# A change to a kernel

A Trainium2 kernel in Tile. Each change is traced through the code before it is run; then its result is given, and at the end why.

## The inputs

The reference program's inputs, by name, type and shape:

~~~text
x: float32 [4096, 512]
adj: int32 [4096, 4096]
L0_gnn_W: float32 [8, 512, 64]
L0_gnn_a: float32 [8, 128, 1]
L1_gnn_W1: float32 [8, 512, 64]
L1_gnn_a1: float32 [8, 128]
L1_gnn_Wo: float32 [512, 512]
L1_gnn_ao: float32 [1024]
L1_gnn_lin1_w: float32 [512, 1024]
L1_gnn_lin1_b: float32 [1024]
L1_gnn_lin2_w: float32 [1024, 512]
L1_gnn_lin2_b: float32 [512]
~~~

## The kernel

This version passes the check below. Parts that the changes do not touch are left out, as marked.

~~~python
import heapq
import math
from contextlib import ExitStack
import concourse.bass as bass
import concourse.tile as tile
from concourse import mybir
from concourse.bass import ts
from concourse.masks import make_identity
from concourse._compat import with_exitstack
F32 = mybir.dt.float32
BF16 = mybir.dt.bfloat16
I32 = mybir.dt.int32
# ... lines 13 to 17 left out
PSUM = bass.MemoryType.PSUM
DRAM = bass.MemoryType.DRAM
P = 128
N = 4096
F = 512
NT = N // P
NB = 512
NBLK = N // NB
NJ = NB // P
FC = F // P
# ... lines 28 to 31 left out
HF = F // 2
# ... lines 33 to 35 left out
HS = 8
# ... lines 37 to 62 left out
class Part:
    def __init__(self, t):
# ... lines 65 to 96 left out
        assert self.off > 0 and self.chunks[0] + self.chunks[1] >= self.n
    def units(self):
# ... lines 99 to 101 left out
        for _ in range(steps - 1):
            assert a + size <= self.off and b - size >= self.chunks[0]
            out.append(([(a, size), (b - size, size)], list(range(size)), list(range(size, 2 * size))))
            a, b = a + size, b - size
        assert b - a <= GC
# ... lines 107 to 120 left out
def dense_path(
# ... lines 122 to 132 left out
    lin1_w: bass.AP,
    lin1_b: bass.AP,
    lin2_w: bass.AP,
    lin2_b: bass.AP,
    out: bass.AP,
):
    nc = tc.nc
    st0 = Stage("l0", 8, 64, dest_first=False)
# ... lines 141 to 151 left out
    mask_t_d = dram.tile([NBLK, P, NT, NB], I8, name="mask_t_d")
    x1_d = dram.tile([N, F], F32, name="x1_d")
    for st in (st0, st1, st2):
        hs = st.heads
        st.h_d = dram.tile([N, hs * st.width], F32, name=f"h_{st.name}")
        st.d_row = dram.tile([hs * NT, P], F32, name=f"drow_{st.name}")
        st.u_row = dram.tile([hs * NT, P], F32, name=f"urow_{st.name}")
        st.v_row = dram.tile([hs * NT, P], F32, name=f"vrow_{st.name}")
        st.s = const.tile([P, hs, NT], F32, name=f"s_{st.name}")
        st.d = const.tile([P, hs, NT], F32, name=f"d_{st.name}")
        st.d2 = const.tile([P, hs, NT], F32, name=f"d2_{st.name}")
# ... lines 163 to 165 left out
    def load_projection(pool, st, w, a):
# ... lines 167 to 171 left out
        with tc.tile_pool(name=f"wload_{st.name}", bufs=2) as wp:
# ... lines 173 to 181 left out
    def project(sb, ps, st, proj, src, t):
# ... lines 183 to 188 left out
        nc.scalar.copy(xt, pt)
        ph = ps.tile([P, hs, dm], F32, name="ph")
        for c in range(FC):
            nc.tensor.matmul(ph, xt[:, c, :], w_sb[:, c], start=(c == 0), stop=(c == FC - 1))
# ... lines 193 to 198 left out
        nc.scalar.copy(h_sb[:, :, :dm], ph)
# ... lines 200 to 212 left out
    def row_shifts(st, first):
        hs = st.heads
        with tc.tile_pool(name=f"mx_{st.name}", bufs=1) as big, tc.tile_pool(
            name=f"mx2_{st.name}", bufs=2
        ) as sb, tc.tile_pool(name=f"mxp_{st.name}", bufs=2, space=PSUM) as ps:
# ... lines 218 to 277 left out
    def load_mask(pool, stage, b, first):
        tiles = []
        for g in range(NT // MG):
            mk = pool.tile([P, MG, NB], I8, name="mkt", bufs=6 if first else 5)
            if first:
                half = MG // 2
                for i in range(2):
                    lo = g * MG + i * half
                    raw = stage.tile([P, half, NB], I32, name="rawt")
                    nc.sync.dma_start(
                        raw,
                        adj_t[lo * P : (lo + half) * P, ts(b, NB)].rearrange(
# ... lines 290 to 300 left out
    def weights(sb, st, masks, h, b):
        ub = sb.tile([P, NB], F32, name="ub")
        nc.sync.dma_start(ub, row_of(st.u_row, h, b * NB, NB))
        vb = sb.tile([P, NB], F32, name="vb")
        nc.sync.dma_start(vb, row_of(st.v_row, h, b * NB, NB))
        for c in range(0, NT, G):
            lg = sb.tile([P, G, NB], F32, name="lg")
            for i in range(G):
                low = sb.tile([P, NB], F32, name="low")
# ... lines 310 to 315 left out
            pw = sb.tile([P, G, NB], F32, name="pw")
            nc.scalar.activation(pw, lg, AF.Exp)
            yield c, pw
    def elu(sb, t):
        ex = sb.tile([P, F], F32, name="ex")
# ... lines 321 to 336 left out
    def heads_attention(st, first, nxt, proj_of, finish):
        hs, dm, w = st.heads, st.dim, st.width
        with ExitStack() as pools:
            big = pools.enter_context(tc.tile_pool(name=f"big_{st.name}", bufs=1))
            proj = load_projection(big, nxt, *proj_of)
# ... lines 342 to 344 left out
            ps = pools.enter_context(tc.tile_pool(name=f"ps_{st.name}", bufs=1, space=PSUM))
            hsb = load_h(big, st)
            cs = column_sums(big, ps, st, hsb).rearrange("p (h w) -> p h w", h=hs)
            for b in range(NBLK):
                masks = load_mask(sb, sb, b, first)
                num = big.tile([P, NJ, hs, w], F32, name="num")
                for h in range(hs):
                    acc = pacc.tile([w, NB], F32, name="acc")
# ... lines 353 to 361 left out
                    ot = sb.tile([w, NB], F32, name="ot")
                    nc.scalar.copy(ot, acc)
# ... lines 364 to 366 left out
                    nc.scalar.copy(num[:, :, h, :], po[:, :, :w])
                o = big.tile([P, NJ, F], F32, name="o")
# ... lines 369 to 383 left out
                for j in range(NJ):
                    project(sb, ps, nxt, proj, o[:, j, :], b * NJ + j)
    def finish0(sb, o, b):
        for j in range(NJ):
            xr = sb.tile([P, F], F32, name="xr")
            nc.sync.dma_start(xr, x[ts(b * NJ + j, P), :])
            nc.gpsimd.tensor_add(o[:, j, :], o[:, j, :], xr)
        tiles = [o[:, j, :] for j in range(NJ)]
        layernorm(sb, tiles, tiles)
        for j in range(NJ):
            nc.sync.dma_start(x1_d[ts(b * NJ + j, P), :], tiles[j])
    def finish1(sb, o, b):
        for j in range(NJ):
            elu(sb, o[:, j, :])
    with tc.tile_pool(name="pre1", bufs=1) as big, tc.tile_pool(name="pre", bufs=3) as sb, \
            tc.tile_pool(name="prep", bufs=2, space=PSUM) as ps:
        proj = load_projection(big, st0, w0, a0)
        for t in range(NT):
            xr = sb.tile([P, F], F32, name="xr")
            nc.sync.dma_start(xr, x[ts(t, P), :])
            project(sb, ps, st0, proj, xr, t)
    row_shifts(st0, first=True)
    heads_attention(st0, True, st1, (w1, a1), finish0)
    row_shifts(st1, first=False)
    heads_attention(st1, False, st2, (wo, ao), finish1)
    st = st2
    row_shifts(st, first=False)
    with tc.tile_pool(name="big_l2", bufs=1) as big, tc.tile_pool(name="sb_l2", bufs=2) as sb, \
            tc.tile_pool(name="wk_l2", bufs=2) as wk, \
            tc.tile_pool(name="acc_l2", bufs=1, space=PSUM) as pacc, \
            tc.tile_pool(name="ps_l2", bufs=1, space=PSUM) as ps:
        hsb = load_h(big, st)
        l1w = big.tile([P, FC, HID], F32, name="l1w")
        nc.sync.dma_start(l1w, lin1_w.rearrange("(c p) o -> p c o", p=P))
        l2w = big.tile([P, HC, F], F32, name="l2w")
        nc.sync.dma_start(l2w, lin2_w.rearrange("(c p) o -> p c o", p=P))
        l1b_r = big.tile([HC, P], F32, name="l1b_r")
        nc.sync.dma_start(l1b_r, lin1_b.rearrange("(c p) -> c p", p=P))
        l1b = big.tile([P, HC], F32, name="l1b")
        pb = ps.tile([P, HC], F32, name="pc")
        nc.tensor.transpose(pb, l1b_r, ident[:HC, :HC])
        nc.vector.tensor_copy(l1b, pb)
        l2b = big.tile([P, F], F32, name="l2b")
        nc.sync.dma_start(l2b, lin2_b.partition_broadcast(P))
        pcs = ps.tile([P, FC], F32, name="p1")
        for c in range(FC):
            for k in range(NT):
                nc.tensor.matmul(
                    pcs[:, c : c + 1], hsb[:, k, ts(c, P)], ones[:, :1],
                    start=(k == 0), stop=(k == NT - 1),
                )
        cs = big.tile([P, FC], F32, name="cs")
        nc.vector.tensor_copy(cs, pcs)
        for b in range(NBLK):
            masks = load_mask(sb, None, b, False)
            acc = [pacc.tile([P, NB], F32, name=f"acc{c}") for c in range(FC)]
            total = sb.tile([P, G, NB], F32, name="total")
            for k, pw in weights(wk, st, masks, 0, b):
                for i in range(G):
                    for c in range(FC):
# ... lines 444 to 451 left out
            den = pacc.tile([P, NB], F32, name="den")
            for i in range(G):
                nc.tensor.matmul(den, ones, total[:, i, :], start=(i == 0), stop=(i == G - 1))
            none = sb.tile([P, NB], F32, name="none")
            nc.vector.tensor_scalar(none, den, 0.5, None, op0=OP.is_lt)
            rd = sb.tile([P, NB], F32, name="rd")
            nc.vector.scalar_tensor_tensor(rd, none, float(N), den, op0=OP.mult, op1=OP.add)
            nc.vector.reciprocal(rd, rd)
            ht = big.tile([P, FC, NB], F32, tag="ht", name="ht")
# ... lines 461 to 467 left out
            hid = big.tile([P, HC, NB], F32, name="hid")
            for k in range(HC):
                p1 = ps.tile([P, NB], F32, name="p1")
                for c in range(FC):
                    nc.tensor.matmul(
                        p1, l1w[:, c, ts(k, P)], ht[:, c, :], start=(c == 0), stop=(c == FC - 1)
                    )
                nc.scalar.activation(hid[:, k, :], p1, AF.Relu, bias=l1b[:, k : k + 1])
            y = big.tile([P, NJ, F], F32, tag="ht", name="y")
            for j in range(NJ):
                xr = sb.tile([P, F], F32, name="xr")
                nc.sync.dma_start(xr, x1_d[ts(b * NJ + j, P), :])
                nc.gpsimd.tensor_add(xr, xr, l2b)
                p2 = ps.tile([P, F], F32, name="pc")
                for k in range(HC):
                    nc.tensor.matmul(
                        p2, hid[:, k, ts(j, P)], l2w[:, k, :], start=(k == 0), stop=(k == HC - 1)
# ... lines 485 to 491 left out
def sparse_path(
# ... lines 493 to 504 left out
    lin1_w: bass.AP,
    lin1_b: bass.AP,
    lin2_w: bass.AP,
    lin2_b: bass.AP,
    out: bass.AP,
):
    nc = tc.nc
    pts = parts()
    for n, p in enumerate(pts):
        p.first = sum(q.n for q in pts[:n])
        p.at = sum(q.blocks for q in pts[:n])
# ... lines 516 to 552 left out
    class Stage2:
        def __init__(self, name, heads, dim, dest_first):
            self.name, self.heads, self.dim, self.dest_first = name, heads, dim, dest_first
            self.row = F + heads if heads > 1 else F + 2
            self.part = HF + heads // 2
            self.wide = HF + heads
            self.table = dram.tile([N + 1, self.row], F32, name=f"table_{name}")
# ... lines 560 to 564 left out
    st0 = Stage2("t0", 8, 64, dest_first=False)
    st1 = Stage2("t1", 8, 64, dest_first=True)
    st2 = Stage2("t2", 1, 512, dest_first=True)
    x1_d = dram.tile([N, F], F32, name="sx1_d")
# ... lines 569 to 573 left out
    def load_projection(pool, sb, st, w, a):
        hs, dm = st.heads, st.dim
        st.w = pool.tile([P, FC, 2, st.wide], F32, name=f"sw_{st.name}")
# ... lines 577 to 597 left out
        def sums(side, c, prod):
            d = (side == 1) == st.dest_first
            if hs > 1:
                nc.vector.tensor_reduce(
                    by_head(st.w[:, c])[:, :, :, dm] if d else st.w[:, c, :, st.part :],
# ... lines 603 to 612 left out
    def turn_in(sb, ps, st, src, t):
        pt = ps.tile([P, FC, P], F32, name="pt", tag="ph")
# ... lines 615 to 622 left out
    def project_half(ps, st, columns, j, n=P):
        ph = ps.tile([P, st.wide], F32, name="ph")
        for c in range(FC):
            nc.tensor.matmul(ph[:n], columns(c), st.w[:, c, j], start=(c == 0), stop=(c == FC - 1))
        return ph
    def project_in(ps, st, columns, n=P):
        return [project_half(ps, st, columns, j, n) for j in range(2)]
    def part_out(st, hrow, ph, j, t, n=P):
        hs = st.heads
        part = HF + hs // 2 if hs > 1 else HF + j
        at = j * st.part if hs > 1 else 1 + j * HF
        nc.scalar.copy(hrow[:n, at : at + part], ph[:n, :part])
        if t < NT:
            m = hs // 2 if hs > 1 else 1 - j
            if m:
                nc.scalar.copy(st.s[:, t, j * m : (j + 1) * m], ph[:, st.wide - m :])
    def project_out(sb, st, halves, t, n=P):
        hs = st.heads
        hrow = sb.tile([P, F + HS], F32, name="hrow")[:n, : st.row]
        if hs == 1:
            nc.scalar.copy(hrow[:, 0:1], ones[:n])
        for j, ph in enumerate(halves):
            part = HF + hs // 2 if hs > 1 else HF + j
            at = j * st.part if hs > 1 else 1 + j * HF
            nc.scalar.copy(hrow[:, at : at + part], ph[:n, :part])
        nc.sync.dma_start(st.table[t * P : t * P + n, :], hrow)
        st.hrow = hrow
        if t < NT:
            for j, ph in enumerate(halves):
                m = hs // 2 if hs > 1 else 1 - j
                if m:
                    nc.scalar.copy(st.s[:, t, j * m : (j + 1) * m], ph[:, st.wide - m :])
    def split_s(sb, st, lo, n):
        shape = [P, n, 2, st.heads]
        s2 = sb.tile([P, 8, 2, HS], F32, name="s2")[:, :n, :, : st.heads]
        nc.vector.tensor_tensor(
            s2,
            st.s[:, lo : lo + n, None, :].to_broadcast(shape),
            half[:, None, :, None].to_broadcast(shape),
            op=OP.mult,
        )
        part = st.s3[:, lo : lo + n]
        nc.vector.tensor_copy(part[:, :, :, 0, :], s2)
        nc.vector.tensor_sub(s2, s2, part[:, :, :, 0, :])
        nc.vector.tensor_copy(part[:, :, :, 1, :], s2)
        nc.vector.tensor_sub(part[:, :, :, 2, :], s2, part[:, :, :, 1, :])
    def row_of_s(diag, ps, st):
        per = min(st.heads, 4)
        for lo in range(0, st.heads, per):
            for h in range(per):
                nc.scalar.activation(diag[:, lo + h], ident, AF.Copy, scale=st.s[:, 0, lo + h : lo + h + 1])
# ... lines 674 to 686 stand in the diff
            if lo < hi:
                nc.vector.tensor_reduce(rest[:, i], st.xparts[:, :, lo:hi], AX.X, OP.add)
            else:
                nc.vector.memset(rest[:, i], 0.0)
        nc.vector.tensor_add(rest[:, 0], rest[:, 0], rest[:, 1])
        nc.vector.tensor_scalar_mul(rest[:, 0], rest[:, 0], 1.0 / N)
        halves = project_in(ps, st, lambda c: rest[:, 0, c : c + 1], 1)
        mrow = pool.tile([1, F + HS], F32, name="mrow")[:, : st.row]
        if st.heads == 1:
            nc.scalar.copy(mrow[:, 0:1], ones[:1])
        for j, ph in enumerate(halves):
            part = HF + st.heads // 2 if st.heads > 1 else HF + j
            at = j * st.part if st.heads > 1 else 1 + j * HF
            nc.scalar.copy(mrow[:, at : at + part], ph[:1, :part])
        return mrow
    def finish_mean(ps, st, mrow):
        lo = 0 if st.heads > 1 else 1
        mid = st.row // 2
        for a, b in ((lo, mid), (mid, st.row)):
            pm = ps.tile([P, st.wide], F32, name="ph")
            nc.tensor.matmul(pm[:1, : b - a], share, st.hrow[:, a:b], start=True, stop=True)
            nc.vector.tensor_add(mrow[:, a:b], mrow[:, a:b], pm[:1, : b - a])
        nc.sync.dma_start(st.table[N : N + 1, :], mrow)
    def edge_constants(big):
# ... lines 711 to 736 left out
        before = big.tile([P, P], F32, name="before")
# ... lines 738 to 742 left out
        after = big.tile([P, P], F32, name="after")
# ... lines 744 to 749 left out
        for i, (key, value) in enumerate((
# ... lines 751 to 754 left out
        def by_parts(name, of, rows=slice(0, P), rest=None):
            out_ = big.tile([P, len(pts)], F32, name=name)
            if rest is not None:
# ... lines 758 to 770 left out
        rooms = {
            "n": by_parts("room_n", lambda p: 2 * p.chunks[0] * P),
            "all": by_parts("room", lambda p: p.n * P),
# ... lines 774 to 776 left out
    class Clock:
        def __init__(self):
            self.now, self.due, self.count, self.spare, self.idle = 0.0, [], 0, 0.0, []
        def later(self, delay, fn, *args):
            self.count += 1
            heapq.heappush(self.due, (self.now + delay, self.count, fn, args))
        def tick(self, cost):
            end = self.now + cost
            self.spare = min(self.spare + 1.5 * cost, 4.0)
            while True:
                if self.due and self.due[0][0] <= end:
                    at, _, fn, args = heapq.heappop(self.due)
                    self.now = max(self.now, at)
                    fn(*args)
                elif self.idle and self.spare > 0 and self.idle[0][0] <= end:
                    at, cost_, fn, args = self.idle.pop(0)
                    self.now = max(self.now, at)
# ... lines 794 to 797 left out
            self.now = end
    def find_edges(big, sb, ps, pk, constants, clock, between):
        frac, places, iota_e, iota_k, row1, own_b, before, values, mids, ends_at, rooms = constants
# ... lines 801 to 809 left out
        heavy = [v for v, p in enumerate(pts) if p.t < 8]
        light = [v for v, p in reversed(list(enumerate(pts))) if p.t >= 8]
# ... lines 812 to 815 left out
        assert sorted(turns_) == list(range(nv))
        tiles = []
# ... lines 818 to 840 left out
        def fill(i):
# ... lines 842 to 845 left out
            for j in [a] + list(range((a // KW + 1) * KW, b, KW)):
                e, w = min(b, (j // KW + 1) * KW), j // KW
                out_ = key[:, j - w0_ : e - w0_]
                ways = [(half_b, sgs[pts[v].t, 0]), (ident_b, sgs[pts[v].t, 1])]
                for i_, (of, sg) in enumerate(ways):
                    nc.tensor.matmul(out_, of, sg[:, j % HW : j % HW + e - j], start=(i_ == 0), stop=False)
                nc.tensor.matmul(out_, places[:, w], frac[:, j % KW : j % KW + e - j], start=False, stop=True)
            clock.spare -= 1.29 * (b - a) / 1024
        def front(v, lst):
# ... lines 855 to 885 left out
            clock.later(2.2, middle, v, qs, lim, off)
        def middle(v, qs, lim, off):
            if comparing:
                return clock.later(0.3, middle, v, qs, lim, off)
# ... lines 890 to 894 left out
            clock.spare -= 0.3
# ... lines 896 to 906 left out
            nc.scalar.copy(rhs[:, :, : k + 1], q2)
# ... lines 908 to 910 left out
            def compare():
                nc.vector.tensor_scalar(here, far, lim[:, 1:2], None, op0=OP.is_lt)
                comparing.remove(v)
                for lo in range(0, p.n, per):
                    clock.later(0.5 + 1e-3 * wide, queue, v, rhs, rest, lo, per)
                yield 0.07 + wide / 960
            clock.later(1.0 + 1e-3 * wide, side.insert, 0, compare())
        waiting, using, side, comparing = [], [], [], []
# ... lines 919 to 923 left out
        def back(v, rhs, rest, lo, per):
# ... lines 925 to 932 left out
            for block, groups, chunks in blocks_in(p, lo, m):
                for of, w in ((rhs, k + 2), (rest, k + 1)):
                    if last:
                        nc.tensor.matmul(*last, start=False, stop=False)
                    clock.spare -= 0.11
# ... lines 938 to 940 left out
            nc.scalar.copy(nl[:, cs], pl[:, :, k + 1])
            clock.later(1.6, pick, v, lo, per, pl)
        def settle(lo, hi):
            if lo == hi:
                return
            assert found.issuperset(range(lo, hi))
# ... lines 947 to 964 left out
        def picks(v, lo, per, pl):
# ... lines 966 to 980 left out
            if waiting:
                clock.later(0.4, back, *waiting.pop(0))
# ... lines 983 to 986 left out
        def step():
            one = side.pop(0)
            cost = next(one, None)
            if cost is not None:
                side.append(one)
                clock.tick(cost)
# ... lines 993 to 1034 left out
        for g, (v, _, a, _) in enumerate(windows):
# ... lines 1036 to 1061 left out
        for n, v in enumerate(turns_):
# ... lines 1063 to 1068 left out
            for cost in maxima(v, cand):
                clock.tick(cost)
# ... lines 1071 to 1074 left out
        while side or clock.due or clock.idle:
            if side:
                step()
            else:
                clock.spare = 1.0
                clock.tick(0.5)
        settle_all()
        assert settled[0] == settled[1]
# ... lines 1083 to 1091 left out
        nc.vector.tensor_tensor(full, pt[:1], rooms["all"][:1], op=OP.is_gt)
# ... lines 1093 to 1095 left out
    def doubt(sb, st):
        rd = st.rd.rearrange("p t h -> p (t h)")
        ok = sb.tile([P, F], F32, name="ex")[:, : NT * st.heads]
# ... lines 1099 to 1103 left out
    def blocks_in(p, lo, m):
        out = []
        for i in range(p.blocks):
            mine = [(g, c - lo) for g, c in enumerate((i, p.off + i)) if i < p.chunks[g] and lo <= c < lo + m]
            if len(mine) == 2:
                out.append((i, slice(0, 2), slice(mine[0][1], mine[1][1] + 1, p.off)))
            elif mine:
# ... lines 1111 to 1113 left out
    class Unit:
# ... lines 1115 to 1119 left out
        def cut(self, m):
            (first, n), = self.runs
            one = Unit(self.t, [(first, m)], [[k for k in slots if k < m] for slots in self.slots])
            two = Unit(self.t, [(first + m, n - m)], [[k - m for k in slots if k >= m] for slots in self.slots])
            one.first, two.last = self.first, self.last
            return [one, two]
# ... lines 1126 to 1134 left out
    def units_of(order):
        units = []
        for t in order:
            if t == 0:
                steps = math.ceil(NT / GC)
                cuts = [NT * i // steps for i in range(steps + 1)]
                units += [Whole(a, b) for a, b in zip(cuts, cuts[1:])]
                continue
            own = [
                Unit(t, [(p.first + i, n) for i, n in runs], slots)
                for p in pts if p.t == t for runs, *slots in p.units()
            ]
            own[0].first = own[-1].last = True
            units += own
        return units
# ... lines 1150 to 1152 left out
    class Attention:
        def __init__(self, st, gp, wk, pacc, ps, sb=None):
            self.st, self.gp, self.wk, self.pacc, self.ps, self.sb = st, gp, wk, pacc, ps, sb
            self.s, self.ls, self.acc, self.seen = {}, {}, {}, {}
        def gather(self, u):
            u.g = self.gp()
            if u.t == 0:
                nc.gpsimd.dma_start(
                    u.g[:, : u.n, : self.st.row],
# ... lines 1162 to 1164 left out
            for k, c in enumerate(u.chunks):
                nc.gpsimd.indirect_dma_start(
                    out=u.g[:, k, : self.st.row],
# ... lines 1168 to 1173 left out
        def spread(self, t):
# ... lines 1175 to 1200 left out
            for cut in cuts[:-1]:
                collect(*scores(*cut))
# ... lines 1203 to 1210 left out
        def spread_all(self, both, turns):
            st = self.st
            for i, some in enumerate(turns):
                lo, hi = some[0].first, some[-1].first + some[-1].n
                pss = self.ps.tile([P, F], F32, name="pss", tag=("px", "py")[i])[:, : 3 * (hi - lo)]
# ... lines 1216 to 1235 left out
        def scores(self, u):
# ... lines 1237 to 1241 left out
            d = by_head(u.g[:, : u.n])[:, :, :, DM] if hs > 1 else u.g[:, : u.n, F + 1 : self.st.row]
# ... lines 1243 to 1260 left out
        def weights_of_first(self, u):
            d = u.g[:, : u.n, F + 1]
# ... lines 1263 to 1270 left out
        def add_first(self, u):
            if u.first:
                self.acc[0] = self.pacc.tile([P, 2, F], F32, name="acc")
            for k in range(u.n):
                for j, (a, b) in enumerate(((0, HF + 1), (HF + 1, F + 1))):
# ... lines 1276 to 1282 left out
        def scale(self, u):
# ... lines 1284 to 1290 left out
            node = {k: nl[:, c : c + 1] for k, c in enumerate(u.chunks)}
            seen, left = self.seen[u.t]
            todo, at = [], 0
            for g, slots in enumerate(u.slots):
                of_g = iota_n[:, g * HN : (g + 1) * HN]
                if hs > 1 and slots:
                    k, n_ = slots[0], len(slots)
                    c = u.chunks[k]
                    assert u.chunks[k : k + n_] == list(range(c, c + n_))
# ... lines 1300 to 1306 left out
                for i, k in enumerate(slots):
# ... lines 1308 to 1320 left out
        def sum(self, u):
# ... lines 1322 to 1324 left out
            if u.first:
                self.acc[u.t] = self.pacc.tile([P, 2, F], F32, name="acc")
            acc, part = self.acc[u.t], self.st.part
            if hs > 1:
                halves = u.g[:, :n].rearrange("p n (j w) -> p (n j) w", j=2)
                ways = [(acc[:, j, :part], lambda k, j=j: halves[:, 2 * k + j]) for j in range(2)]
            else:
                ways = [
                    (acc[:, 0, : HF + 1], lambda k: u.g[:, k, : HF + 1]),
                    (acc[:, 1, 1 : HF + 1], lambda k: u.g[:, k, HF + 1 : F + 1]),
                ]
            for m in sorted({x[0] for x in todo}):
                for out_, rows in ways:
# ... lines 1338 to 1342 left out
        def inverse(self, sb, t):
            rd = self.st.rd[:, t]
            if self.st.heads > 1:
                nc.vector.reciprocal(
                    rd.rearrange("p (j h) -> p j h", j=2), by_head(self.acc[t][:, :, : self.st.part])[:, :, :, DM]
# ... lines 1348 to 1350 left out
        def normal(self, sb, t, o=None):
            if o is None:
                o = sb.tile([P, F], F32, name="o")
            acc, rd = self.acc.pop(t), self.st.rd[:, t]
            if self.st.heads > 1:
                shape = [P, 2, HS // 2, DM]
                nc.vector.tensor_tensor(
                    o.rearrange("p (j h w) -> p j h w", j=2, w=DM),
                    by_head(acc[:, :, : self.st.part])[:, :, :, :DM],
# ... lines 1360 to 1367 left out
    class First:
        def __init__(self, at, sb, pacc, turns):
            self.at, self.st, self.sb, self.pacc, self.turns = at, at.st, sb, pacc, turns
            self.total = sb.tile([P, 2, at.st.part], F32, name="total0", bufs=1)
# ... lines 1372 to 1374 left out
        def ask(self):
            while self.asked < min(self.summed + DW, NT):
                rows = self.rows[self.asked] = self.sb.tile([P, F + HS], F32, name="rows0", bufs=DW)
# ... lines 1378 to 1380 left out
        def make(self, step=0):
# ... lines 1382 to 1388 left out
            d8 = self.sb.tile([P, HS], F32, name="d8", bufs=2)
            w = self.w[b] = self.sb.tile([P, HS, P], F32, name="w0", bufs=DW)
            nc.scalar.activation(d8, d, AF.Copy, scale=0.8)
            nc.scalar.activation(d, d, AF.Exp, scale=0.2)
            for h in range(HS):
                nc.scalar.activation(w[:, h], self.st.s_row[:, h], AF.Exp, scale=0.8, bias=d8[:, h : h + 1])
            for h in range(HS):
                nc.scalar.activation(rows[:, h, :DM], rows[:, h, :DM], AF.Copy, scale=rows[:, h, DM : DM + 1])
        def sort_out(self):
# ... lines 1398 to 1402 left out
            nc.vector.scalar_tensor_tensor(
                w, w, 1.0, mask0[:, self.turns[b], None, :].to_broadcast([P, HS, P]), op0=OP.max, op1=OP.mult
            )
        def add(self, n):
            acc = self.acc = self.pacc.tile([P, 2, F], F32, name="acc")
            lo, hi = self.summed, min(self.summed + n, self.sorted)
            self.summed = hi
            for b in range(lo, hi):
                rows, w = self.rows.pop(b), self.w.pop(b)
                for j in range(2):
                    for k in range(HS // 2):
                        h = j * HS // 2 + k
                        nc.tensor.matmul(
                            acc[:, j, k * HD : (k + 1) * HD], w[:, h], rows[:, h * HD : (h + 1) * HD],
                            start=(b == lo and k == 0), stop=(b == hi - 1 and k == HS // 2 - 1),
# ... lines 1418 to 1420 left out
        def take(self):
            if self.acc is None:
                return
            part = self.acc[:, :, : self.st.part]
            if self.begun:
                nc.vector.tensor_copy(self.total, part)
            else:
                nc.vector.tensor_add(self.total, self.total, part)
# ... lines 1429 to 1431 left out
    def elu(sb, o):
        ex = sb.tile([P, F], F32, name="ex")
        nc.scalar.activation(ex, o, AF.Relu, scale=-1.0)
        nc.scalar.activation(ex, ex, AF.Exp, scale=-1.0)
        return lambda: nc.vector.scalar_tensor_tensor(o, ex, -1.0, o, op0=OP.add, op1=OP.max)
    def layernorm(sb, y):
        bs = sb.tile([P, 6], F32, name="bs")
        nc.vector.bn_stats(bs, y)
        mv = sb.tile([P, 2], F32, name="mv")
        nc.vector.bn_aggr(mv, bs)
        rs = sb.tile([P, 2], F32, name="rstd")
        lg, r = rs[:, 0:1], rs[:, 1:2]
        nc.scalar.activation(lg, mv[:, 1:2], AF.Ln, bias=eps)
        nc.scalar.activation(r, lg, AF.Exp, scale=-0.5)
        def rest():
            nc.vector.scalar_tensor_tensor(lg, mv[:, 1:2], EPS, r, op0=OP.add, op1=OP.mult)
            nc.vector.scalar_tensor_tensor(lg, lg, -0.5, r, op0=OP.mult, op1=OP.mult)
            nc.vector.scalar_tensor_tensor(r, lg, 1.5, r, op0=OP.add, op1=OP.mult)
            nc.vector.tensor_scalar(y, y, mv[:, 0:1], r, op0=OP.subtract, op1=OP.mult)
        return rest
    def heads_layer(gp, wk, sb, pp, st, nxt, fetch, finish, clear):
        many = [t for i in range(8) for t in (2 + i, NT // 2 - i)][: NT // 2 - 1]
        order = [t for pair in zip(range(NT - 1, NT // 2, -1), many) for t in pair] + [1]
# ... lines 1455 to 1460 stand in the diff
                tc.tile_pool(name=f"hq_{st.name}", bufs=2, space=PSUM, reuse_waits="tile") as ps, \
                tc.manual_schedule():
            at = Attention(st, gp, wk, pacc, one, whole)
# ... lines 1464 to 1471 stand in the diff
                at.gather(u)
            for t in order[:2]:
                extra[t] = fetch(t)
            for _ in range(DW):
                first.make()
                first.sort_out()
            first.add(DW)
            first.take()
            for t in order[:2]:
                at.spread(t)()
            at.weights(units[0])
            def divide_first():
                at.inverse(sb, 0)
                o = at.normal(sb, 0, spare())
                finish(o, 0, extra.pop(0))()
                return norm, 0, o, lambda: None
            def spare():
                return first.sb.tile([P, F + HS], F32, name="rows0", bufs=DW)[:, :F]
            def divide(t):
                at.inverse(sb, t)
                o = at.normal(sb, t)
                return norm, t, o, finish(o, t, extra.pop(t))
            def norm(t, o, rest):
                rest()
                xt = turn_in(pp, ps, nxt, o, t)
                return project, t, xt
            def project(t, xt):
                return rows, t, project_in(ps, nxt, lambda c: xt[:, c, :])
            def rows(t, halves):
                project_out(pp, nxt, halves, t)
                out_.add(t)
                if t == 0:
                    return row, 0
                lo, n = next((lo, n) for lo, n in groups if lo <= t < lo + n)
                return (split, lo, n) if out_.issuperset(range(lo, lo + n)) else None
            def row(t):
                row_of_s(first.sb.tile([P, HS, P], F32, name="w0", bufs=DW), ps, nxt)
            def split(lo, n):
                split_s(pp, nxt, lo, n)
            def run(of):
                mine = [way for way in ways if way[0] is of]
                for way in ([w for w in mine if w[1] != 0] or mine)[:1]:
                    ways.remove(way)
                    nxt_ = of(*way[1:])
                    if nxt_:
                        ways.append(nxt_)
            ways, out_, resting = [], set(), None
            for i, u in enumerate(units):
                pos = order.index(u.t)
                spread = None
# ... lines 1522 to 1527 stand in the diff
                if i > 0:
                    first.make(i)
                held = None
                at.scale(u)
                first.take()
                if taken:
                    first.add(DB)
                    held = divide(order[pos - 1]) if pos > 0 else None
                    if first.summed == NT:
                        extra[0] = fetch(0, spare())
                        resting = i + 2
# ... lines 1539 to 1553 stand in the diff
                elif u.first and pos > 0:
                    ways.append((divide, order[pos - 1]))
                    run(divide)
                if i == resting:
# ... lines 1558 to 1565 stand in the diff
                    if of is rows and len(out_) == NT:
                        finish_mean(ps, nxt, mrow)
    late = layers.enter_context(tc.tile_pool(name="late", bufs=1, side="right"))
    st0.s_row = st1.s_row = late.tile([P, HS, P], F32, name="s_row")
    with ExitStack() as pools:
        big = pools.enter_context(tc.tile_pool(name="eb", bufs=1))
        sb = pools.enter_context(tc.tile_pool(name="es", bufs=2))
        ps = pools.enter_context(tc.tile_pool(name="ep", bufs=1, space=PSUM))
        pp = pools.enter_context(tc.tile_pool(name="eq", bufs=2, space=PSUM))
        pk = pools.enter_context(tc.tile_pool(name="ek", bufs=2, space=PSUM))
        constants = edge_constants(big)
        clock = Clock()
        xsum = big.tile([P, F], F32, name="xsum")
        def weigh(steps, gap, lag):
            for i, make in enumerate(steps):
                clock.later(i * gap, lambda make=make: clock.later(lag, make()))
        xrs = {}
        def ask0(t):
            if t < NT:
                xrs[t] = sb.tile([P, F], F32, name="xr")
                nc.sync.dma_start(xrs[t], x[ts(t, P), :])
        def turn0(t):
            xr = xrs.pop(t)
            pt = pp.tile([P, FC, P], F32, name="pt", tag="ph")
            for c in range(FC):
                nc.tensor.transpose(pt[:, c, :], xr[:, ts(c, P)], ident)
            xt = sb.tile([P, FC, P], F32, name="xt")
# ... lines 1593 to 1602 stand in the diff
            if j == 0:
                clock.idle.append((clock.now + 0.5, 1.95, half0, (t, xt, 1)))
        def out0(t, ph, j):
            if j == 0:
                clock.hrow = sb.tile([P, F + HS], F32, name="hrow")
            part_out(st0, clock.hrow, ph, j, t)
            if j == 0:
                return
            nc.sync.dma_start(st0.table[ts(t, P), :], clock.hrow)
            if t % 8 == 7:
                clock.later(0.5, split_s, sb, st0, t - 7, 8)
# ... lines 1614 to 1620 stand in the diff
            raw = sb.tile([P, 8, P], I32, name="raw0", bufs=1)
            nc.sync.dma_start(raw, adj_t[c * 8 * P : (c + 1) * 8 * P, 0:P].rearrange("(c p) n -> p c n", p=P))
            clock.later(4.0, lambda: nc.vector.tensor_scalar(mask0[:, ts(c, 8)], raw, 0.5, None, op0=OP.is_gt))
        def between(n):
            if n in (6, 9, 12, 15):
                mask_of_0((n - 6) // 3)
            if n < 0:
                clock.later(5.0, weigh, load_projection(big, sb, st0, w0, a0), 1.4, 2.8)
                clock.later(12.0, ask0, 0)
                clock.later(12.0, ask0, 1)
                clock.idle.append((clock.now + 18.0, 0.95, turn0, (0,)))
            if n == 14:
                steps = load_projection(late, sb, st1, w1, a1)
                clock.later(20.0, weigh, steps, 4.0, 3.0)
            if n == 22:
                steps = load_projection(late, sb, st2, wo, ao)
                clock.later(20.0, weigh, steps, 4.0, 3.0)
        find_edges(big, sb, ps, pk, constants, clock, between)
    keep = ctx.enter_context(tc.tile_pool(name="lk", bufs=GT, reuse_waits="tile"))
    wk = ctx.enter_context(tc.tile_pool(name="lw", bufs=3, reuse_waits="tile"))
    sb = ctx.enter_context(tc.tile_pool(name="ls", bufs=2, reuse_waits="tile"))
    pp = layers.enter_context(tc.tile_pool(name="lp", bufs=2, side="right", reuse_waits="tile"))
    more = layers.enter_context(tc.tile_pool(name="lg", bufs=GB - GT, side="right", reuse_waits="tile"))
    whole = layers.enter_context(tc.tile_pool(name="lf", bufs=1, side="right", reuse_waits="tile"))
    turns = [0]
    def gp():
        turns[0] += 1
        return (keep if (turns[0] - 1) % GB < GT else more).tile([P, GC, F + HS], F32, name="g")
    def fetch0(t, xr=None):
        if xr is None:
            xr = sb.tile([P, F], F32, name="xr", bufs=3)
# ... lines 1652 to 1658 left out
            nc.sync.dma_start(x1_d[ts(t, P), :], o)
        return rest
    heads_layer(gp, wk, sb, pp, st0, st1, fetch0, finish0, True)
    heads_layer(gp, wk, sb, pp, st1, st2, lambda t, xr=None: None, lambda o, t, _: elu(sb, o), False)
    with tc.tile_pool(name="ta", bufs=2, space=PSUM, reuse_waits="tile") as pacc, \
            tc.tile_pool(name="tp", bufs=1, space=PSUM, reuse_waits="tile") as ps, tc.manual_schedule():
        few = NT - 12
        blocks = [[NT - 1, NT - 2], [NT - 3, NT - 4], [NT - 5, NT - 6, NT - 10, NT - 11]]
        blocks += [[1 + b, few // 2 - b, few // 2 + 1 + b, few - b] for b in range(few // NJ)]
        blocks.insert(4, [NT - 9, 0, NT - 8, NT - 7])
        assert sorted(sum(blocks, [])) == list(range(NT))
        order = [t for block in blocks for t in block]
        units = units_of(order)
        units[:1] = units[0].cut(2)
        at = Attention(st2, lambda: keep.tile([P, GC, F + HS], F32, name="g"), wk, pacc, ps)
        for u in units[:GT]:
            at.gather(u)
        middle = next(i for i, p in enumerate(pts) if 2 * p.first >= total)
        at.spread_all(scores2, [pts[middle:], pts[:middle]])
        layers.close()
        big = at.sb = ctx.enter_context(tc.tile_pool(name="tb", bufs=1, side="right", reuse_waits="tile"))
# ... lines 1680 to 1688 stand in the diff
        def fold(t):
            o = at.normal(sb, t)
            elu(sb, o)()
            return o
        def turn(t, o):
            b = next(b for b, block in enumerate(blocks) if t in block)
            j, nb = blocks[b].index(t), len(blocks[b])
            if j == 0:
                while any(r[0] in firsts and r[1] == b - 2 for r in ready):
                    piece()
                hts[b] = big.tile([P, FC, NB], F32, name="sht", bufs=2)
            pt = ps.tile([P, FC, P], F32, name="pt")
            for c in range(FC):
                nc.tensor.transpose(pt[:, c, :], o[:, ts(c, P)], ident)
            nc.scalar.copy(hts[b][:, :, ts(j, P)], pt)
            if j == nb - 1:
                size = NB // (nb * HN)
                if nb > 2 and not prepared[0]:
                    prepared[0] = 1
                    ready.append((sums_of_l1w,))
                if nb == 2:
# ... lines 1710 to 1730 left out
        def bank(name):
            return ps.tile([P, NB], F32, name=name, tag=name)
# ... lines 1733 to 1747 left out
        def sums_of_l1w():
            rest, prepared[0] = left_sums(
                *(l1w[:, ts(i, 2), ts(j, NB)] for j in range(2) for i in range(2)), ("l1s1", "l1s2", "l1s4"), [P, 2, NB]
            )
            rest()
        def sums_of_l2w():
            prepared[1] = right_sums(
                *(l2w[:, ts(i, 4), ts(j, HF)] for i in range(2) for j in range(2)), ("l2t1", "l2t2", "l2t4"), [P, 4, HF]
# ... lines 1756 to 1760 left out
        def product1(out_, i, own, ks):
            a, b = prepared[0][i - 1], own["right"][i - 1]
            out_ = out_.rearrange("p (k n) -> p k n", k=len(ks))
            for m, k in enumerate(ks):
# ... lines 1765 to 1775 left out
        def relu(to, src, ks, lo):
            for m, k in enumerate(ks):
# ... lines 1778 to 1781 left out
        def plain(b, ks):
            if ks[0] == 0:
                hids[b] = big.tile([P, HC, NB], F32, name="shid")
            for i, k in enumerate(ks):
                n = len(blocks[b]) * P
                p1 = bank(("px", "py")[i])[:, :n]
                for c in range(FC):
                    nc.tensor.matmul(
                        p1, l1w[:, c, ts(k, P)], hts[b][:, c, :n], start=(c == 0), stop=(c == FC - 1)
# ... lines 1791 to 1794 left out
        def first1(b, ks, own):
            if ks[0] == 0:
                hids[b] = big.tile([P, HC, NB], F32, name="shid")
                shape = [P, 2, NB // 2]
# ... lines 1799 to 1804 left out
            def rest():
                own["u1"] = big.tile([P, NB], F32, name="u1")
                nc.scalar.copy(own["u1"], x_)
# ... lines 1808 to 1813 left out
        def first2(b, ks, own):
# ... lines 1815 to 1817 left out
            def rest():
                own["u2"], own["u4"] = big.tile([P, NB], F32, name="u2"), big.tile([P, NB], F32, name="u4")
# ... lines 1820 to 1844 left out
        def load(b, r, own, i):
            own[i] = xr = big.tile([P, F], F32, name="xr2") if i else sb.tile([P, F], F32, name="xr", bufs=3)
            nc.sync.dma_start(xr, x1_d[ts(blocks[b][i * len(blocks[b]) // 2 + r], P), :])
        def second1(b, r, own):
# ... lines 1849 to 1853 left out
            def rest():
                if r == 0:
                    rest_()
                own["u1"] = big.tile([P, NB], F32, name="u1")[:, :HF]
                nc.scalar.copy(own["u1"], x_[:, :HF])
# ... lines 1859 to 1862 left out
        def second2(b, r, own):
# ... lines 1864 to 1867 left out
            def rest():
                own["u2"], own["u4"] = (big.tile([P, NB], F32, name=n)[:, :HF] for n in ("u2", "u4"))
# ... lines 1870 to 1893 left out
                store(b, len(blocks[b]) // 2 + r, own[1])
            open_.append(rest)
        firsts = plain, first1, first2, first3, first4
        at.weights(units[0])
        l1b = big.tile([P, HC], F32, name="sl1b")
        def size_of(u):
            return u.n if u.t else 2 * u.n
        pace = {t: 0.0 for t in blocks[0]}
        for last, block in zip(blocks, blocks[1:]):
            chunks = sum(size_of(u) for u in units if u.t in block)
            pace.update((t, 4 * len(last) / chunks) for t in block)
        due, folded = 0.0, None
        for i, u in enumerate(units):
            if i == 2:
                pb = ps.tile([P, HC], F32, name="pt")
                nc.tensor.transpose(pb, l1b_r, ident[:HC, :HC])
                nc.vector.tensor_copy(l1b, pb)
            pos = order.index(u.t)
            if folded:
                turn(*folded)
                folded = None
            if i in (8, 12):
# ... lines 1916 to 1921 stand in the diff
            if i + GT < len(units):
                at.gather(units[i + GT])
            close()
            if u.first and pos > 0:
                folded = order[pos - 1], fold(order[pos - 1])
            due = min(due + size_of(u) * pace[u.t], 5.0)
            while due >= 1 and ready:
                due -= 1
                piece()
        if folded:
            turn(*folded)
        at.inverse(sb, order[-1])
        turn(order[-1], fold(order[-1]))
        doubt(sb, st2)
        piece()
        nc.vector.tensor_scalar(worst[:, 0:1], worst[:, 0:1], 1.0, None, op0=OP.is_ge)
        pf = ps.tile([P, FC, P], F32, name="pt")
        nc.tensor.matmul(pf[:1, 0, 0:1], worst[:, 0:1], ones, start=True, stop=True)
        nc.vector.tensor_copy(flag, pf[:1, 0, 0:1])
        while ready:
            piece()
# ... lines 1943 to 1959 left out
def kernel(**inputs):
# ... lines 1961 to 1964 left out
    host = {
# ... lines 1966 to 1974 left out
        "lin1_w": given["L1_gnn_lin1_w"],
        "lin1_b": given["L1_gnn_lin1_b"],
        "lin2_w": given["L1_gnn_lin2_w"],
# ... lines 1978 to 1987 left out
    args.append(nc.dram_tensor("out_0_dram", (N, F), F32, kind="ExternalOutput").ap())
# ... lines 1989 to 1992 left out
~~~

## The check

Each version is built for the chip and then run in the instruction-level simulator with its race detector on. The run must end, and the outputs must be finite and agree with the reference within bounds. A version can fail by a data race, a semaphore race, a deadlock, NaN or inf, wrong values, a read of memory that it has not written, or a refusal by the build. The simulator fills memory that was never written with NaN and refuses most reads of bytes that still belong to an earlier tile. Tile gives a tile its slot at its first write; tiles of one tag take their slots in the order in which the code first writes them, while other ready work may be reordered; a deadlock over slots is found when the kernel is built.

## Change 1, to the kernel above

~~~diff
--- before.py
+++ after.py
@@ -674,13 +674,14 @@
             pr = ps.tile([P, 4, P], F32, name="pr", tag="ph")[:, :per]
             nc.tensor.matmul(pr, ones_w, diag[:, lo : lo + per], start=True, stop=True)
             nc.scalar.copy(st.s_row[:, lo : lo + per], pr)
-    def project_mean(sb, ps, st, xsum):
+    def project_mean(sb, ps, st, xsum, mrow):
         pm = ps.tile([P, FC], F32, name="pm", tag="ph")
         for c in range(FC):
             nc.tensor.matmul(pm[:, c : c + 1], xsum[:, ts(c, P)], share, start=True, stop=True)
         mean = sb.tile([P, FC], F32, name="mean")
         nc.scalar.copy(mean, pm)
-        project_out(sb, st, project_in(ps, st, lambda c: mean[:, c : c + 1], 1), NT, 1)
+        for j, ph in enumerate(project_in(ps, st, lambda c: mean[:, c : c + 1], 1)):
+            nc.scalar.copy(mrow[:, j * st.part : (j + 1) * st.part], ph[:1, : st.part])
     def mean_of_all_but(pool, ps, st, t):
         rest = pool.tile([P, 2, FC], F32, name="rest_mean")
         for i, (lo, hi) in enumerate(((0, t), (t + 1, NT))):
@@ -1455,6 +1456,7 @@
         assert sorted(order) == list(range(1, NT))
         units = units_of(order)
         units[-1:] = units[-1].cut(units[-1].n - 2)
+        units[:1] = units[0].cut(2)
         groups = [(1, 1), (2, 6), (8, 8), (16, 8), (24, 8)]
         with tc.tile_pool(name=f"ha_{st.name}", bufs=2, space=PSUM, reuse_waits="tile") as pacc, \
                 tc.tile_pool(name=f"hp_{st.name}", bufs=1, space=PSUM, reuse_waits="tile") as one, \
@@ -1464,8 +1466,7 @@
             extra = {}
             if clear:
                 for _ in range(GB):
-                    g = gp().rearrange("p k f -> p (k f)")
-                    nc.vector.memset(g, 0.0)
+                    nc.vector.memset(gp().rearrange("p k f -> p (k f)").bitcast(BF16), 0.0)
             first = First(at, whole, pacc, order[:-1] + [0, 1])
             first.ask()
             for u in units[:GB]:
@@ -1522,6 +1523,7 @@
                 if u.first and pos + 2 < NT - 1:
                     spread = at.spread(order[pos + 2])
                     extra[order[pos + 2]] = fetch(order[pos + 2])
+                run(project)
                 if i + 1 < len(units):
                     at.weights(units[i + 1])
                 taken = u.first and first.sorted - first.summed >= min(DB, NT - first.summed) > 0
@@ -1539,15 +1541,11 @@
                 at.sum(u)
                 if i + GB < len(units):
                     at.gather(units[i + GB])
-                run(project)
+                late_split = [way for way in ways if way[0] is split]
                 run(rows)
+                run(row)
                 if first.sorted < first.made - 1 or first.made == NT:
                     first.sort_out()
-                run(split)
-                run(row)
-                if i == len(units) - 2:
-                    assert all(way[0] is split for way in ways)
-                    mrow = mean_of_all_but(pp, ps, nxt, u.t)
                 run(norm)
                 if held:
                     ways.append(held)
@@ -1558,8 +1556,13 @@
                     ways.append(divide_first())
                 if spread:
                     spread()
+                if late_split:
+                    run(split)
             assert resting and resting < len(units) - 4
+            assert all(way[0] is split for way in ways)
             ways.append((divide, order[-1]))
+            run(divide)
+            mrow = mean_of_all_but(pp, ps, nxt, order[-1])
             while ways:
                 for of in (project, rows, row, split, norm, divide):
                     run(of)
@@ -1593,10 +1596,15 @@
             nc.scalar.copy(xt, pt)
             if t == 0:
                 nc.gpsimd.tensor_copy(xsum, xr)
-            else:
+            elif t < NT - 1:
                 nc.gpsimd.tensor_add(xsum, xsum, xr)
+            if t == NT - 2:
+                clock.idle.append((clock.now + 2.0, 2.3, mean_of_most, ()))
             ask0(t + 2)
             clock.idle.append((clock.now + 2.0, 1.95, half0, (t, xt, 0)))
+        def mean_of_most():
+            clock.mrow = sb.tile([1, F + HS], F32, name="mrow", bufs=1)[:, : st0.row]
+            project_mean(sb, pp, st0, xsum, clock.mrow)
         def half0(t, xt, j):
             ph = project_half(pp, st0, lambda c: xt[:, c, :], j)
             clock.later(1.5, out0, t, ph, j)
@@ -1614,7 +1622,8 @@
             if t == 0:
                 clock.later(1.0, row_of_s, sb.tile([P, HS, P], F32, name="diag", bufs=1), pp, st0)
             if t == NT - 1:
-                clock.later(2.0, project_mean, sb, pp, st0, xsum)
+                st0.hrow = clock.hrow
+                clock.later(0.5, lambda: finish_mean(pp, st0, clock.mrow))
             else:
                 clock.idle.append((clock.now, 0.95, turn0, (t + 1,)))
         def mask_of_0(c):
@@ -1680,9 +1689,7 @@
         l1b_r = big.tile([HC, P], F32, name="sl1b_r")
         nc.sync.dma_start(l1b_r, lin1_b.rearrange("(c p) -> c p", p=P))
         l1w = big.tile([P, FC, HID], F32, name="sl1w")
-        nc.sync.dma_start(l1w, lin1_w.rearrange("(c p) o -> p c o", p=P))
         l2w = big.tile([P, HC, F], F32, name="sl2w")
-        nc.sync.dma_start(l2w, lin2_w.rearrange("(c p) o -> p c o", p=P))
         l2b = big.tile([P, F], F32, name="sl2b")
         nc.sync.dma_start(l2b, lin2_b.partition_broadcast(P))
         hts, hids, rights, lefts, ready, open_, prepared = {}, {}, {}, {}, [], [], [None, None]
@@ -1916,6 +1923,10 @@
                 doubt(sb, st0 if i == 8 else st1)
             if i + 1 < len(units):
                 at.weights(units[i + 1])
+            if i < 2:
+                nc.scalar.dma_start(l1w[:, ts(i, 2)], lin1_w[ts(i, F // 2), :].rearrange("(c p) o -> p c o", p=P))
+            elif i < 4:
+                nc.scalar.dma_start(l2w[:, ts(i - 2, 4)], lin2_w[ts(i - 2, NB), :].rearrange("(c p) o -> p c o", p=P))
             if u.first and pos > 0:
                 at.inverse(sb, order[pos - 1])
             at.add(u)
~~~

### Trace

**Step 1. Inventory, in diff order.**
- `project_mean` takes `mrow` and copies two PSUM halves into it, instead of calling `project_out`. PSUM tag `ph`.
- `heads_layer`: `units[:1] = units[0].cut(2)`, one more unit.
- The clearing memset goes through `.bitcast(BF16)` on the GB gather tiles.
- `run(project)` moves ahead of `at.weights(units[i + 1])`.
- `run(rows)` and `run(row)` come before `sort_out`. `run(split)` goes last, gated by `late_split`. `mean_of_all_but` leaves the loop.
- After the loop: assert, append `divide`, `run(divide)`, `mean_of_all_but(..., order[-1])`.
- `turn0`: `xsum` omits tile 31. `mean_of_most` enters `clock.idle` at t = 30, with tile `mrow` [1, 520].
- `out0`: at t = 31, `finish_mean` replaces `project_mean`.
- Last stage: `l1w` and `l2w` load in halves from `nc.scalar` at i = 0..3.

**Step 2. Shapes of the layer-0 mean.** With 8 heads, `part` = 256 + 4 = 260, `row` = 520 and `wide` = 264. The new copies write `mrow` columns 0..259 and 260..519, so all 520 are covered. Matmul `pm` has lhsT `xsum[:, ts(c, P)]` [128,128] and rhs `share` [128,1], as before. `finish_mean` takes lo = 0, mid = 260 and adds `share`ᵀ × `hrow[:, a:b]`, a [1,260] result in a [P,264] tile. Each add reads one PSUM operand on VectorE, which the Trainium skill's PSUM page allows. It stores to `table[4096:4097]`, the row that `project_out` with t = NT wrote.

**Step 3. Does the mean count every tile once?** `xsum` gets t = 0 by copy and t = 1..30 by add. Tile 31 comes through `hrow`, written by `part_out` for j = 0 at 0..259 and j = 1 at 260..519. Projection is linear, so the sum is the same up to rounding. `st0.hrow = clock.hrow` is set before the callback, and no later `out0` allocates another `hrow`.

**Step 4. Can `finish_mean` run before `mrow` exists?** At turn0(30), `mean_of_most` is appended to `idle`, then half0(30,0). half0(30,1) is appended later, out0(30) later still, and only that appends turn0(31). `tick` takes `idle.pop(0)`, and only when `idle[0]` is due, so the list is FIFO. `mean_of_most` precedes turn0(31) and hence out0(31). The t = 30 add into `xsum` is emitted before the append. The order holds.

**Step 5. `ph` has two slots in pool `eq`: does the mean exceed them?** It needs pm, then two halves live together. Any other `ph` tile whose reader is emitted later would make three. turn0(30) copies its `pt` at once, half0(30,0) is queued behind `mean_of_most`, and the halves of tile 29 were read by out0(29), which queued turn0(30). `row_of_s` reads its tile at once. `load_projection` is handed no PSUM pool. Two slots suffice. `finish_mean` uses one at a time.

**Step 6. The cut.** `order[0]` is 31 in `heads_layer`, and `cut` needs a single run. The last stage already applies `units[0].cut(2)` to `units_of` of an order that also begins with 31, so the same unit object shape is cut there. `first` stays on piece one and `last` on piece two. For hs > 1, `scale` asserts contiguous chunks within slots. A single run cut at 2 keeps its chunks consecutive. An empty slot list is skipped by `if hs > 1 and slots`. The extra trip calls `first.make(i)` once more before tile 2. The guard is in left-out lines, but `make` is already called on every trip after all 32 are made, so one exists for that case.

**Step 7. Memset.** Zero bits are the same in bf16 and fp32. The view is contiguous SBUF, 2·GC·520 elements, and covers all bytes. GB calls to `gp()` leave the modulo of `turns` unchanged.

**Step 8. `project` earlier: does anything take a `ph` slot before `rows` reads?** Between them lie weights, scale, `first.take`/`add`, `divide`, `sum` and `gather`. `Attention` got `one` as its PSUM pool, First uses `pacc`, and `divide` works on `acc`. Inside a trip, `turn_in` (in `norm`) and `row_of_s` are the other `ph` users, and both run after `run(rows)`. `norm` of trip i produces `xt` and `project` of trip i+1 reads it, as before. `row` takes a `w0` slot: it happens after `resting`, when `first.summed == NT` and all `w` are popped.

**Step 9. Drain and the new assert.** The order ends 17, 9, 1. Tile 9 is divided at trip i0 (first unit of tile 1), normed at i0+1, and projected and rowed at i0+2. The old assert at len−2 required i0+2 ≤ len−2, and tile 1's unit count has not changed. So at the end of the loop only splits can remain. Tile 0: `resting` ≤ len−5, norm by len−4 or a trip or so later if it yields, with project and rows following. This fits too. Tile 17's split (16,8) and tile 9's (8,8) are one trip or more apart, the latter by i0+3 ≤ len−1. Would two leftover splits call `finish_mean` twice? They would, since each pass runs one split, but both have run by then: pass one does the norm, pass two does project, rows, `finish_mean` and split (1,1), and `ways` is empty.

**Step 10. `mean_of_all_but(…, 1)`.** It reads `xparts` 0 and 2..31. Every other norm has been issued by the assert, and tile 1's norm has not. No `ph` is outstanding, since `run(divide)` only produces a norm. `mrow` exists before `finish_mean`, and `nxt.hrow` then belongs to tile 1.

**Step 11. Weight loads.** i = 0,1: `l1w[:, 0:2]`, `[:, 2:4]` from rows 0..255, 256..511. i = 2,3: `l2w[:, 0:4]`, `[:, 4:8]` from rows 0..511, 512..1023. Everything is covered. First reader: a piece made ready when tile 30 is turned. Tile 31 has two or more units and tile 30 at least one, so tile 29's first unit is i ≥ 3, its fold gives a turn at i ≥ 4, and the pieces follow. All four loads are emitted earlier, and Tile puts the waits. A plain copy from the ACT queue is legal, per the Trainium skill's DMA page.

**Step 12. Space.** `mrow` adds 2080 bytes per partition to pool `es`. The total cannot be formed from the printed lines.

**Step 13. Weighing.** No fault was found. The riskiest new access is `finish_mean` reading `clock.mrow` and `clock.hrow`, closed by the FIFO `self.idle.pop(0)` and by `st0.hrow = clock.hrow`. What remains is the unseen `make` guard and the 2 KiB of growth. The forecast is a pass.

Verdict before the run: it passes the check (chance of passing: 83 in 100).

### Result

The version passed the check. It also gave the right result on a Trainium2 chip.

## Why change 1 passed

A near version deadlocked:

~~~text
DeadlockException: Deadlock detected!
Tile rows0_9529 (needed by I-9530, InstDMACopy from kernel.py::1377) is waiting for a slot of tag 'rows0' (without tag= or offset=, a tile's tag is its name) of pool 'lf' (bufs=4); all of that tag's slots are held by rows0_9336, rows0_9338, rows0_9340, rows0_9342.
Tile pr_9107 (needed by I-9108, InstMatmult from kernel.py::673) is waiting for a slot of tag 'ph' of pool 'hq_t0' (bufs=2); all of that tag's slots are held by ph_9066, ph_9071.
If the tiles on a line above must be live at the same time, raise bufs= for their tag or give some of them another tag.
  line 2000, in kernel: with tile.TileContext(nc) as tc:
~~~

From that version to this one:

~~~diff
--- before.py
+++ after.py
@@ -415,5 +415,7 @@
         hsb = load_h(big, st)
         l1w = big.tile([P, FC, HID], F32, name="l1w")
+        nc.sync.dma_start(l1w, lin1_w.rearrange("(c p) o -> p c o", p=P))
         l2w = big.tile([P, HC, F], F32, name="l2w")
+        nc.sync.dma_start(l2w, lin2_w.rearrange("(c p) o -> p c o", p=P))
         l1b_r = big.tile([HC, P], F32, name="l1b_r")
         nc.sync.dma_start(l1b_r, lin1_b.rearrange("(c p) -> c p", p=P))
@@ -1540,7 +1542,7 @@
                 if i + GB < len(units):
                     at.gather(units[i + GB])
-                run(row)
                 late_split = [way for way in ways if way[0] is split]
                 run(rows)
+                run(row)
                 if first.sorted < first.made - 1 or first.made == NT:
                     first.sort_out()
@@ -1688,7 +1690,5 @@
         nc.sync.dma_start(l1b_r, lin1_b.rearrange("(c p) -> c p", p=P))
         l1w = big.tile([P, FC, HID], F32, name="sl1w")
-        nc.sync.dma_start(l1w, lin1_w.rearrange("(c p) o -> p c o", p=P))
         l2w = big.tile([P, HC, F], F32, name="sl2w")
-        nc.sync.dma_start(l2w, lin2_w.rearrange("(c p) o -> p c o", p=P))
         l2b = big.tile([P, F], F32, name="sl2b")
         nc.sync.dma_start(l2b, lin2_b.partition_broadcast(P))
~~~

The place most likely to break is the two-slot PSUM tag `ph` of pool `hq_t0` inside `tc.manual_schedule()`. The change moves `run(project)` to the top of the trip, and `project_in` fills both slots with halves that only `rows`, through `project_out`, reads. No other `ph` tile may be written in between.

The passing version keeps this with `run(rows)` followed at once by `run(row)`. When `rows` handles tile 0 it appends `row`, which runs in the same trip with both halves already read.

The near version has `run(row)` before `run(rows)`. `row` for tile 0 then runs one trip later, after `run(project)` has taken both slots for another tile. Its message says so: `pr_9107`, needed by the matmul of `row_of_s`, waits for tag `ph`, bufs=2, held by `ph_9066` and `ph_9071`. The two names are five apart, which fits one tile and the `FC` = 4 matmuls of `project_half` between them, so they are the two halves, whose reader stands after `row_of_s` in the fixed order. The other lines that differ only place loads of `l1w` and `l2w`: the near version left them out of the dense path, a second fault that takes no slot of `ph` and that this message does not report.

The `rows0` line is likely a consequence: `rows0_9336` to `rows0_9342` look like the next layer's first four asks, and `rows0_9529` a later one, all behind the blocked layer.

The deciding rule, two slots and a wait for their readers, comes from the code and the message. Before the change, `run(project)` and `run(rows)` were adjacent, so nothing came between.

The trace in hindsight. The forecast was right. Step 8 decided it: it listed the `ph` users between `run(project)` and `rows` and found that `turn_in` and `row_of_s` "both run after `run(rows)`", which is exactly the order the near version breaks. Recounted: two halves fill bufs=2, the order ends 17, 9, 1, `mrow` is 520 × 4 = 2080 bytes, and `mean_of_all_but` covers `xparts` 0 and 2..31. Step 6 rested on the left-out guard of `make`, and step 12 could not form the space total. The pass settles both doubts for this build.

To carry over. When a producer that fills every slot of a PSUM tag is moved earlier under a manual schedule, list each deferred step that takes a tile of that tag and check that it is issued after the readers of the held tiles, including a step queued in one trip and run in the next.
